# A change to a kernel

A Trainium2 kernel in Tile for eight cores. Each change is traced through the code before it is run; then its result is given, and at the end why.

## The inputs

From the reference program:

~~~python
kernel_name = 'mk_adaln_d1_jaxref_r8_4649f5'
~~~

The reference program's inputs, by name, type and shape, before any split over the cores:

~~~text
L0_attn_x: bfloat16 [4, 512, 256]
L0_attn_attn_norm_w: bfloat16 [256]
L0_attn_ffn_norm_w: bfloat16 [256]
L0_attn_w_qkv: bfloat16 [768, 256]
L0_attn_w_o: bfloat16 [256, 256]
L0_attn_w_up: bfloat16 [1024, 256]
L0_attn_w_down: bfloat16 [256, 512]
L0_ffn_Wg: bfloat16 [704, 256]
L0_ffn_Wu: bfloat16 [704, 256]
L0_ffn_Wd: bfloat16 [256, 704]
L0_ffn_Wr: bfloat16 [8, 256]
L0_ffn_Ag: bfloat16 [8, 16, 256]
L0_ffn_Bg: bfloat16 [8, 704, 16]
L0_ffn_Au: bfloat16 [8, 16, 256]
L0_ffn_Bu: bfloat16 [8, 704, 16]
L0_ffn_Ad: bfloat16 [8, 16, 704]
L0_ffn_Bd: bfloat16 [8, 256, 16]
L0_c: bfloat16 [4, 256]
L0_wmod: bfloat16 [256, 1536]
~~~

## The kernel

This version passes the check below.

~~~python
import ml_dtypes
import numpy as np
from concourse import mybir
from concourse.libnrt import PhysicalAddress, get_dma_mask_from_physical, logical_to_physical_core_id
BF = mybir.dt.bfloat16
F32 = mybir.dt.float32
F16 = mybir.dt.float16
ALU = mybir.AluOpType
ACT = mybir.ActivationFunctionType
AX = mybir.AxisListType
NEG = -1.0e30
EPS = 1e-5
def input_shard_spec():
    all8 = ("core_a", "core_b", "hbm")
    return {
        "L0_attn_w_o": (all8, None),
        "L0_attn_w_up": (all8, None),
        "L0_attn_w_down": (all8, None),
        "L0_ffn_Wg": (all8, None),
        "L0_ffn_Wu": (all8, None),
        "L0_ffn_Wd": (all8, None),
        "L0_ffn_Ag": (all8, None, None),
        "L0_ffn_Au": (all8, None, None),
        "L0_ffn_Ad": (all8, None, None),
        "L0_ffn_Bg": (None, all8, None),
        "L0_ffn_Bu": (None, all8, None),
        "L0_ffn_Bd": (None, all8, None),
        "L0_attn_x": (("core_a", "core_b"), "hbm", None),
        "L0_c": (("core_a", "core_b"), None),
    }
def _consts():
    p = np.arange(128)
    ident = np.eye(128)
    p32 = np.arange(32)
    tri = np.where(p32[None, :] > (p % 32)[:, None], NEG, 0.0)
    i32 = (p32[None, :] == (p % 32)[:, None]) * 1.0
    ones = np.ones((128, 128))
    perm = np.zeros((128, 128))
    perm[p ^ 4, p] = 1.0
    lm = [np.where(p[None, :] > (p % 32)[:, None] + 32 * ch, NEG, 0.0) for ch in range(4)]
    half = (p // 4) % 2
    inv = 1.0 / 10000.0 ** ((p % 4) * 2 / 8.0)
    ang = inv[:, None] * p[None, :]
    cos = np.cos(ang)
    sin = np.sin(ang) * np.where(half == 1, 1.0, -1.0)[:, None]
    pm = ((p[:, None] // 8) % 4 == np.arange(4)[None, :]).astype(np.float64)
    iota = np.tile(np.repeat(np.arange(8.0), 16), (128, 1))
    bfc = np.concatenate([ident, perm, tri, i32, pm, ones] + lm + [iota], 1).astype(ml_dtypes.bfloat16)
    return bfc, np.concatenate([cos, sin], 1).astype(np.float32)
def kernel(tc, ins, outs):
    nc = tc.nc
    V, S, G, T = nc.vector, nc.scalar, nc.gpsimd, nc.tensor
    out = outs[0]
    bfc, tabs = _consts()
    cb_d = nc.inline_tensor(bfc, name="cbf")
    cb2_d = nc.inline_tensor(tabs, name="cf32")
    with (
        tc.sbuf_pool(name="w", bufs=1) as W,
        tc.sbuf_pool(name="a", bufs=1) as A,
        tc.sbuf_pool(name="r", bufs=3) as R,
        tc.psum_pool(name="ps", bufs=2) as P,
        nc.allow_non_contiguous_dma(reason="small loads"),
    ):
        def wt(name, shape, dt=BF):
            return W.tile(shape, dt, name=name)
        def at(name, shape, dt=BF):
            return A.tile(shape, dt, name=name)
        ring = [3, 0, 1, 2, 4]
        def pbank(i, dt=F32):
            return P.tile([128, 512 if dt == F32 else 1024], dt, name="p%d" % i, bufs=1)
        def bank(dt=F32):
            ring.append(ring.pop(0))
            return pbank(ring[-1], dt)
        def wbank(dt=F32):
            return pbank(6, dt)
        def cbank(b, dt=F32):
            return pbank((5, 7)[b], dt)
        D = nc.sync.dma_start
        cT = wt("cT", [128, 2])
        D(out=cT[:], in_=ins["L0_c"][:, :].rearrange("o (k p) -> p (o k)", p=128))
        x_sb = wt("x_sb", [128, 2, 256])
        D(out=x_sb[:], in_=ins["L0_attn_x"][:, :, :].rearrange("o (b p) d -> p (o b) d", p=128))
        wmod = wt("wmod", [128, 2, 1536])
        wsrc = ins["L0_wmod"][:, :].rearrange("(k p) n -> p k n", p=128)
        D(out=wmod[:, :, 0:512], in_=wsrc[:, :, 0:512])
        cbf = wt("cbf", [128, 1092])
        D(out=cbf[:, 0:324], in_=cb_d[:, 0:324])
        qkv_n = wt("qkv_n", [128, 6, 256])
        qsrc = ins["L0_attn_w_qkv"][:, :].rearrange("(c p) h -> p c h", p=128)
        D(out=qkv_n[:, 0:4:2], in_=qsrc[:, 0:4:2])
        nw = wt("nw", [128, 4])
        D(out=nw[:, 0:2], in_=ins["L0_attn_attn_norm_w"][:].rearrange("(k p) -> p k", p=128))
        D(out=qkv_n[:, 1:4:2], in_=qsrc[:, 1:4:2])
        cf = wt("cf", [128, 256], F32)
        D(out=cf[:], in_=cb2_d[:, :])
        def shard(name, key, n, d, src=None):
            t = wt(name, [n, d])
            D(out=t[:], in_=ins[key][:, :] if src is None else src)
            return t
        up_n = shard("up_n", "L0_attn_w_up", 128, 256)
        wg_n = shard("wg_n", "L0_ffn_Wg", 88, 256)
        wu_n = shard("wu_n", "L0_ffn_Wu", 88, 256)
        dn_n = shard("dn_n", "L0_attn_w_down", 32, 512)
        wo_n = shard("wo_n", "L0_attn_w_o", 32, 256)
        wd_n = shard("wd_n", "L0_ffn_Wd", 32, 704)
        ad_n = shard("ad_n", "", 16, 704, ins["L0_ffn_Ad"][0, :, :])
        ag_n = shard("ag_n", "", 16, 256, ins["L0_ffn_Ag"][0, :, :])
        au_n = shard("au_n", "", 16, 256, ins["L0_ffn_Au"][0, :, :])
        lo_n = {}
        for key, n in (("Bg", 88), ("Bu", 88), ("Bd", 32)):
            lo_n[key] = wt(key + "_n", [n, 8, 16])
            D(out=lo_n[key][:], in_=ins["L0_ffn_" + key][:, :, :].rearrange("e f r -> f e r"))
        D(out=qkv_n[:, 4:6], in_=qsrc[:, 4:6])
        D(out=cbf[:, 324:1092], in_=cb_d[:, 324:1092])
        D(out=wmod[:, :, 512:1536], in_=wsrc[:, :, 512:1536])
        wr_n = wt("wr_n", [8, 256])
        D(out=wr_n[:], in_=ins["L0_ffn_Wr"][:, :])
        D(out=nw[:, 2:4], in_=ins["L0_attn_ffn_norm_w"][:].rearrange("(k p) -> p k", p=128))
        ident, perm, tri, i32 = cbf[:, 0:128], cbf[:, 128:256], cbf[:, 256:288], cbf[:, 288:320]
        ones, iota = cbf[:, 324:452], cbf[:, 964:1092]
        th = at("th", [128, 2], F32)
        sc = at("sc", [128, 2], F32)
        shi = at("shi", [128, 2], F16)
        shb = at("shb", [128, 4, 128], F16)
        idh = wt("idh", [128, 128], F16)
        nwf = wt("nwf", [128, 2], F32)
        TS = [slice(0, 128), slice(128, 256)]
        h = at("h", [128, 2, 256], F32)
        hT = at("hT", [128, 2, 256], F16)
        wqk = at("wqk", [128, 2, 2, 2, 128])
        wv = at("wv", [128, 2, 256])
        rotT = at("rotT", [128, 2, 2, 2, 128])
        xh = at("xh", [128, 2, 256], F16)
        sq = at("sq", [128, 2, 256])
        rq = at("rq", [128, 2], F32)
        dq = at("dq", [128, 2, 128], F16)
        qks = at("qks", [128, 4, 256], F32)
        xf = at("xf", [128, 2, 256], F32)
        nmr = at("nmr", [128, 2], F32)
        modrow = at("modrow", [128, 512], F32)
        W_WO, W_UP, W_DN, W_G, W_U, W_WD, W_AG, W_AU, W_AD, W_BG, W_BU, W_BD, W_N = 0, 64, 320, 448, 624, 800, 992, 1024, 1056, 1152, 1240, 1328, 1360
        FO = [0, 128, 256, 384, 512, 576]
        part = wt("part", [128, W_N])
        allw = wt("allw", [128, 8, W_N])
        def tr(pt, o, src):
            T.transpose(pt[0:src.shape[1], o:o + src.shape[0]], src, ident[0:src.shape[0], 0:src.shape[0]])
        gT = at("gT", [128, 2, 704])
        uT = at("uT", [128, 2, 704])
        arT = at("arT", [128, 2, 264])
        bgT = at("bgT", [128, 704])
        buT = at("buT", [128, 704])
        adT = at("adT", [128, 6, 128])
        gu5 = at("gu5", [128, 2, 128])
        bz5 = at("bz5", [128, 2, 128])
        pm = wt("pm", [128, 4], F32)
        hm = wt("hm", [128, 4, 128], F16)
        i32x = wt("i32x", [128, 32, 16])
        zero = wt("zero", [128, 512])
        mhalf = wt("mhalf", [128, 1], F32)
        mcol = wt("mcol", [128, 1])
        oneh = wt("oneh", [128, 128], F16)
        v9 = at("v9", [128, 2, 32, 9], F16)
        qkT = at("qkT", [128, 4, 256], F16)
        mqk = at("mqk", [128, 4, 2, 4, 128], F16)
        GR = [slice(32 * g, 32 * g + 32) for g in range(4)]
        nm = at("nm", [128, 2, 2, 4, 4])
        dg = at("dg", [128, 2, 2, 32, 16])
        pTs = [A.tile([128, 32, 128], F16, name="pT%d" % b) for b in range(2)]
        ctxT = at("ctxT", [128, 2, 256], F16)
        x2 = at("x2", [128, 2, 256], F32)
        x2T = at("x2T", [128, 2, 256], F16)
        g2 = at("g2", [128, 512], F32)
        modc = at("modc", [128, 4], F32)
        def wmov(o, n=32):
            return allw[:, :, o:o + n]
        def upw(f, kc):
            return allw[:, f, W_UP + 128 * kc:W_UP + 128 * kc + 128]
        def warm(n, rhs=None, i=6):
            pw = pbank(i)
            for _ in range(n):
                T.matmul(pw[:], lhsT=zero[:, 0:128] if rhs is None else idh[:], rhs=zero[:] if rhs is None else rhs, start=True, stop=True)
        def qk_project(c, i):
            pa = pbank(i)
            for w, o in ((wqk, 0), (rotT, 256)):
                for kc in range(2):
                    T.matmul(pa[:, o:o + 256], lhsT=w[:, c % 2, kc, c // 2], rhs=hT[:, kc], start=kc == 0, stop=kc == 1)
            return pa
        def rope(pa, c):
            t12 = R.tile([128, 2, 256], F32, name="t12", bufs=4)
            V.tensor_tensor(t12[:].rearrange("p w (b t) -> p w b t", b=2), pa[:].rearrange("p (w b t) -> p w b t", w=2, b=2),
                            cf[:].rearrange("p (w t) -> p w t", w=2).unsqueeze(2).to_broadcast([128, 2, 2, 128]), ALU.mult)
            G.tensor_tensor(qks[:, c], t12[:, 0], t12[:, 1], ALU.add)
        def scale(c):
            V.tensor_tensor(qkT[:, c], qks[:, c], prq[:, 0:256], ALU.mult)
        def mask(c, b, E):
            src = qkT[:, c, TS[b]]
            if E is not S:
                E.tensor_tensor(mqk[:, c, b], src.unsqueeze(1).to_broadcast([128, 4, 128]), hm[:], ALU.mult)
            for j in range(4 if E is S else 0):
                S.activation(mqk[:, c, b, j], src, ACT.Copy, scale=pm[:, j:j + 1])
        def pass1(dst, b, c, ch):
            n = 32 * ch + 32
            for ps in GR:
                T.matmul(dst[ps], lhsT=qkT[ps, c, b * 128 + 32 * ch:b * 128 + 32 * ch + 32], rhs=mqk[ps, 2 + c, b, :, 0:n], start=True, stop=False, skip_group_check=True)
            d4 = dst.rearrange("p (j k) -> p j k", j=4)
            for ps in GR:
                T.matmul(d4[ps, :, n - 32:n], lhsT=ident[ps, ps], rhs=tri[ps].unsqueeze(1).to_broadcast([32, 4, 32]), start=False, stop=True, skip_group_check=True)
        def scores1(b, c, banks):
            x3 = pbank(banks[0])
            pass1(x3[:], b, c, 3)
            yield x3[:], 3
            x20 = pbank(banks[1])
            pass1(x20[:, 0:384], b, c, 2)
            pass1(x20[:, 384:512], b, c, 0)
            yield x20[:, 0:384], 2
            yield x20[:, 384:512], 0
            x1 = pbank(banks[2])
            pass1(x1[:, 0:256], b, c, 1)
            yield x1[:, 0:256], 1
        def rmax(b, c, xs):
            src, ch = xs
            V.tensor_reduce(nm[:, b, c, :, ch], src.rearrange("p (j k) -> p j k", k=32 * ch + 32), AX.X, ALU.max, negate=True)
        def diag(b, c):
            V.tensor_tensor(dg[:, b, c], nm[:, b, c].rearrange("p j h -> p (j h)").unsqueeze(1).to_broadcast([128, 32, 16]), i32x[:], ALU.mult)
        def scores2(b, c, banks):
            s2 = [pbank(i) for i in banks]
            for g, ps in enumerate(GR):
                T.matmul(s2[g][:], lhsT=ones[ps], rhs=dg[ps, b, c].rearrange("p q (j h) -> p j h q", j=4), start=True, stop=False, skip_group_check=True)
            for ch in range(4):
                for g, ps in enumerate(GR):
                    T.matmul(s2[g][:].rearrange("p (j h q) -> p j h q", j=4, h=4)[:, :, ch], lhsT=cbf[ps, 452 + 128 * ch:580 + 128 * ch],
                             rhs=i32[ps].unsqueeze(1).to_broadcast([32, 4, 32]), start=False, stop=False, skip_group_check=True)
            for g, ps in enumerate(GR):
                T.matmul(s2[g][:], lhsT=qkT[ps, 2 + c, TS[b]], rhs=mqk[ps, c, b], start=False, stop=True, skip_group_check=True)
            return s2
        def exps(b, c, s2):
            for g in range(4):
                h0 = c * 16 + g * 4
                S.activation(pTs[b][:, h0:h0 + 4].rearrange("p a k -> p (a k)"), s2[g][:], ACT.Exp, scale=8 ** -0.5)
        def context_mm(b, c, cx):
            for hh in range(16 * c, 16 * c + 16):
                T.matmul(cx[:, hh * 9:hh * 9 + 9], lhsT=pTs[b][:, hh], rhs=v9[:, b, hh], start=True, stop=True)
        gab = at("gab", [128, 512], F32)
        gsg = at("gsg", [128, 512], F32)
        xg = at("xg", [128, 2, 256], F32)
        x3 = at("x3", [128, 2, 256], F32)
        aT = at("aT", [128, 4, 256], F16)
        h2T = at("h2T", [128, 2, 256], F16)
        oh = at("oh", [128, 2, 2, 128])
        ow = at("ow", [128, 2, 2, 128])
        zT = at("zT", [128, 2, 2, 128], F16)
        zm = at("zm", [128, 2, 2, 2, 128])
        mw = at("mw", [128, 2, 2, 128])
        hb = at("hb", [128, 2, 6, 128])
        hs = at("hs", [128, 2, 6, 256])
        mine = [at("mine%d" % b, [128, 256]) for b in range(2)]
        land = at("land", [128, 2, 7, 256])
        jk2 = at("jk2", [1, 1], F32)
        ga, gb = gab[:, 0:256], gab[:, 256:512]
        def gate(j):
            s = slice(256 * j, 256 * j + 256)
            V.scalar_tensor_tensor(gab[:, s], g2[:, s], -1.0, g2[:, s], ALU.mult, ALU.max)
            yield
            V.tensor_scalar(gsg[:, s], g2[:, s], 0.0, 0.5, ALU.is_ge, ALU.subtract)
            yield
            V.scalar_tensor_tensor(gab[:, s], gab[:, s], 0.5, gsg[:, s], ALU.max, ALU.mult)
            yield
        class Block:
            def __init__(self, b):
                self.b, self.ts = b, TS[b]
            def small(self, name, n=1, dt=F32):
                return at("%s%d" % (name, self.b), [128, n], dt)
            def psum(self, dt=F32):
                return cbank(self.b, dt)
            def cx(self, c, cx=None):
                self.cxt = getattr(self, "cxt", None) if cx is None else cx
                if self.cxt is None:
                    self.cxt = bank()
                context_mm(self.b, c, self.cxt)
            def cxa(self):
                self.cx(0)
            def cxb(self):
                self.cx(1)
            def rc(self):
                self.rcp = at("rc%d" % self.b, [128, 32, 1], F32)
                V.reciprocal(self.rcp[:], self.cxt[:, 0:288].rearrange("p (h d) -> p h d", d=9)[:, :, 8:9])
            def cn(self):
                self.cnt = at("cn%d" % self.b, [128, 256], F16)
                V.tensor_tensor(self.cnt[:].rearrange("p (h d) -> p h d", d=8), self.cxt[:, 0:288].rearrange("p (h d) -> p h d", d=9)[:, :, 0:8],
                                self.rcp[:].to_broadcast([128, 32, 8]), ALU.mult)
            def transposed(self, src, pt):
                for kc in range(2):
                    T.transpose(pt[:, kc * 128:kc * 128 + 128], src[:, kc * 128:kc * 128 + 128], idh[:])
                return pt
            def Tc(self):
                self.pt = self.transposed(self.cnt, self.psum(F16) if self.b else bank(F16))
            def ct(self):
                V.tensor_copy(ctxT[:, :, self.ts], self.pt[:, 0:256].rearrange("p (k t) -> p k t", k=2))
            def wo(self):
                self.po = self.psum() if self.b else bank()
                for kc in range(2):
                    T.matmul(self.po[:, 0:256], lhsT=ctxT[:, kc, self.ts], rhs=wmov(W_WO + 32 * kc), start=kc == 0, stop=kc == 1)
            def x2(self):
                V.tensor_tensor(x2[:, self.b], h[:, self.b], self.po[:, 0:256], ALU.add)
            def bn(self):
                self.st = self.small("st", 6)
                V.bn_stats(self.st[:], x2[:, self.b])
            def ag(self):
                self.mv = self.small("mv", 2)
                V.bn_aggr(self.mv[:], self.st[:])
            def ms(self):
                self.msq = self.small("msq")
                V.scalar_tensor_tensor(self.msq[:], self.mv[:, 0:1], self.mv[:, 0:1], self.mv[:, 1:2], ALU.mult, ALU.add)
            def power(self, src, name):
                ve, rs = self.small(name + "v"), self.small(name + "r")
                V.tensor_scalar(ve[:], src, EPS, None, ALU.add)
                G.tensor_tensor(rs[:], ve[:], mhalf[:], ALU.pow)
                return rs
            def pw(self):
                self.rs = self.power(self.msq[:], "pa")
            def hn(self):
                self.hnt = at("hna%d" % self.b, [128, 256], F16)
                V.tensor_scalar(self.hnt[:], x2[:, self.b], self.rs[:], None, ALU.mult)
            def T(self):
                self.pt = self.transposed(self.hnt, self.psum(F16))
            def xT(self):
                for kc in range(2):
                    V.tensor_scalar(x2T[:, kc, self.ts], self.pt[:, kc * 128:kc * 128 + 128], nwf[:, kc:kc + 1], None, ALU.mult)
            def G(self):
                G.tensor_tensor(xg[:, self.b], x2[:, self.b], ga, ALU.mult)
                G.tensor_tensor(xg[:, self.b], xg[:, self.b], x_sb[:, self.b], ALU.add)
            def U(self, f):
                pg = bank()
                for o, fo in ((0, f), (128, 4 + f)):
                    for kc in range(2):
                        T.matmul(pg[:, o:o + 128], lhsT=upw(fo, kc), rhs=x2T[:, kc, self.ts], start=kc == 0, stop=kc == 1)
                sg = R.tile([128, 128], F32, name="slu", bufs=4)
                S.activation(sg[:], pg[:, 0:128], ACT.Silu)
                self.up = getattr(self, "up", {})
                self.up[f] = sg, pg
            def a(self, f):
                sg, pg = self.up[f]
                V.scalar_tensor_tensor(aT[:, f, self.ts], sg[:], 2.0 ** -6, pg[:, 128:256], ALU.mult, ALU.mult)
            def W(self):
                self.pd = self.psum()
                for f in range(4):
                    T.matmul(self.pd[:, 0:256], lhsT=aT[:, f, self.ts], rhs=wmov(W_DN + 32 * f), start=f == 0, stop=f == 3)
            def t(self):
                self.t3 = at("t3%d" % self.b, [128, 256], F32)
                V.scalar_tensor_tensor(self.t3[:], self.pd[:, 0:256], 64.0, ga, ALU.mult, ALU.mult)
            def x(self):
                V.tensor_tensor(x3[:, self.b], self.t3[:], xg[:, self.b], ALU.add)
            def n(self):
                self.st = self.small("st2", 6)
                V.bn_stats(self.st[:], x3[:, self.b])
            def g(self):
                self.mv = self.small("mv2", 2)
                V.bn_aggr(self.mv[:], self.st[:])
            def p(self):
                self.rs = self.power(self.mv[:, 1:2], "pb")
            def h(self):
                self.hnt = at("hnb%d" % self.b, [128, 256], F16)
                V.tensor_scalar(self.hnt[:], x3[:, self.b], self.mv[:, 0:1], self.rs[:], ALU.subtract, ALU.mult)
            def E(self):
                for kc in range(2):
                    V.tensor_scalar(h2T[:, kc, self.ts], self.pt[:, kc * 128:kc * 128 + 128], modc[:, 2 + kc:3 + kc], modc[:, kc:kc + 1], ALU.mult, ALU.add)
            def L(self):
                self.pl = self.psum()
                for kc in range(2):
                    T.matmul(self.pl[:, 0:8], lhsT=h2T[:, kc, self.ts], rhs=arT[:, kc, 256:264], start=kc == 0, stop=kc == 1)
                pz = bank()
                for i in range(2):
                    for kc in range(2):
                        T.matmul(pz[:, i * 128:i * 128 + 128], lhsT=arT[:, kc, i * 128:i * 128 + 128], rhs=h2T[:, kc, self.ts], start=kc == 0, stop=kc == 1)
                S.copy(zT[:, self.b].rearrange("p a b -> p (a b)"), pz[:, 0:256])
            def m(self):
                self.m8 = self.small("m8", 8)
                V.max(self.m8[:], self.pl[:, 0:8])
            def i(self):
                self.ix = self.small("ix", 8, mybir.dt.uint32)
                V.max_index(self.ix[:], self.m8[:], self.pl[:, 0:8])
            def f(self):
                self.ixf = self.small("ixf", 8)
                V.tensor_copy(self.ixf[:], self.ix[:])
            def o(self):
                for k in range(2):
                    V.tensor_scalar(oh[:, self.b, k], iota, self.ixf[:, k:k + 1], None, ALU.is_equal)
            def P(self):
                self.pm1 = self.psum()
                for k in range(2):
                    T.matmul(self.pm1[:, k * 128:k * 128 + 128], lhsT=oh[:, self.b, k], rhs=ident, start=True, stop=True)
            def z(self):
                V.tensor_tensor(zm[:, self.b], self.pm1[:, 0:256].rearrange("p (k t) -> p k t", k=2).unsqueeze(1).to_broadcast([128, 2, 2, 128]),
                                zT[:, self.b].unsqueeze(2).to_broadcast([128, 2, 2, 128]), ALU.mult)
            def ra(self):
                self.d8 = self.small("d8", 8)
                V.tensor_scalar(self.d8[:], self.m8[:], self.m8[:, 0:1], None, ALU.subtract)
            def rt(self):
                self.t8 = self.small("t8", 8)
                S.activation(self.t8[:], self.d8[:], ACT.Tanh, scale=0.5)
            def rb(self):
                self.u8, self.v8 = self.small("u8", 8), self.small("v8", 8)
                G.tensor_scalar(self.u8[:], self.t8[:], -1.0, 1.0, ALU.mult, ALU.add)
                G.tensor_scalar(self.v8[:], self.t8[:], 1.0, None, ALU.add)
            def rd(self):
                V.reciprocal(self.u8[:], self.u8[:])
            def re(self):
                self.s4 = self.small("s4", 4)
                G.tensor_tensor(self.v8[:], self.v8[:], self.u8[:], ALU.mult)
                G.tensor_tensor(self.s4[:], self.v8[:, 0:4], self.v8[:, 4:8], ALU.add)
                G.tensor_tensor(self.s4[:, 0:2], self.s4[:, 0:2], self.s4[:, 2:4], ALU.add)
                G.tensor_tensor(self.s4[:, 2:3], self.s4[:, 0:1], self.s4[:, 1:2], ALU.add)
            def rf(self):
                V.reciprocal(self.s4[:, 3:4], self.s4[:, 2:3])
            def rg(self):
                G.tensor_scalar(self.v8[:, 0:2], self.v8[:, 0:2], self.s4[:, 3:4], None, ALU.mult)
            def rh(self):
                for k in range(2):
                    V.tensor_scalar(ow[:, self.b, k], iota, self.ixf[:, k:k + 1], self.v8[:, k:k + 1], ALU.is_equal, ALU.mult)
            def R(self):
                pm2 = wbank()
                for k in range(2):
                    T.matmul(pm2[:, k * 128:k * 128 + 128], lhsT=ow[:, self.b, k], rhs=ident, start=True, stop=True)
                S.copy(mw[:, self.b].rearrange("p a b -> p (a b)"), pm2[:, 0:256])
            def H(self):
                self.pt = self.transposed(self.hnt, self.psum(F16))
        NP = [slice(0, 128)] * 5 + [slice(64, 128)]
        def moe(b):
            st, pend = {}, {}
            def base(f):
                n = NP[f]
                b16 = R.tile([128, 2, 128], F16, name="b16", bufs=4)
                pb = bank()
                if f < 5:
                    fs = slice(f * 128, f * 128 + 128)
                    for i, w in enumerate((gT, uT)):
                        for kc in range(2):
                            T.matmul(pb[:, i * 128:i * 128 + 128], lhsT=w[:, kc, fs], rhs=h2T[:, kc, TS[b]], start=kc == 0, stop=kc == 1)
                    S.copy(b16[:].rearrange("p a b -> p (a b)"), pb[:, 0:256])
                    gate, up = pb[:, 0:128], pb[:, 128:256]
                else:
                    for kc in range(2):
                        T.matmul(pb[:, 0:128], lhsT=gu5[:, kc], rhs=h2T[:, kc, TS[b]], start=kc == 0, stop=kc == 1)
                    S.copy(b16[:, 0], pb[:, 0:128])
                    gate, up = pb[0:64, 0:128], pb[64:128, 0:128]
                sg = R.tile([128, 128], F32, name="slu", bufs=4)
                S.activation(sg[n], gate, ACT.Silu)
                st[f] = b16
                pend[f] = lambda: V.tensor_tensor(hb[n, b, f], sg[n], up, ALU.mult)
            def slots(f):
                n = NP[f]
                b16 = st[f]
                pk = bank()
                zr = [zm[:, b, i].rearrange("p k t -> p (k t)") for i in range(2)]
                if f < 5:
                    fs = slice(f * 128, f * 128 + 128)
                    for i, lb in enumerate((bgT, buT)):
                        sl = pk[:, 256 * i:256 * i + 256]
                        T.matmul(sl, lhsT=lb[:, fs], rhs=zr[i], start=True, stop=False)
                        T.matmul(sl, lhsT=idh[:], rhs=b16[:, i].unsqueeze(1).to_broadcast([128, 2, 128]), start=False, stop=True)
                    gate, up = pk[:, 0:256], pk[:, 256:512]
                else:
                    for i in range(2):
                        T.matmul(pk[:, 0:256], lhsT=bz5[:, i], rhs=zr[i], start=i == 0, stop=False)
                    T.matmul(pk[:, 0:256], lhsT=idh[:], rhs=b16[:, 0].unsqueeze(1).to_broadcast([128, 2, 128]), start=False, stop=True)
                    gate, up = pk[0:64, 0:256], pk[64:128, 0:256]
                sk = R.tile([128, 256], F32, name="slk")
                S.activation(sk[n], gate, ACT.Silu)
                pend[f + 8] = lambda: V.tensor_tensor(hs[n, b, f], sk[n], up, ALU.mult)
            acc = []
            def down(f):
                n = NP[f]
                if not acc:
                    acc.append(cbank(b))
                    T.matmul(acc[0][:], lhsT=zero[:, 0:128], rhs=wmod[:, 0, 0:512], start=True, stop=False, skip_group_check=True)
                T.matmul(acc[0][:, 0:256], lhsT=adT[n, f], rhs=hs[n, b, f], start=False, stop=f == 4, skip_group_check=True)
                T.matmul(acc[0][:, 256:512], lhsT=hb[n, b, f], rhs=allw[n, :, W_WD + 32 * f:W_WD + 32 * f + 32], start=False, stop=False, skip_group_check=True)
            def tail():
                pzd, pf = acc[0][:, 0:256], acc[0][:, 256:512]
                zd = R.tile([128, 2, 128], BF, name="zd")
                V.tensor_tensor(zd[:].rearrange("p a b -> p (a b)"), pzd, mw[:, b].rearrange("p a b -> p (a b)"), ALU.mult)
                yield
                for k in range(2):
                    T.matmul(pf, lhsT=zd[:, k], rhs=wmov(W_BD), start=False, stop=k == 1, skip_group_check=True)
                yield
                t = R.tile([128, 256], F32, name="t3")
                V.tensor_tensor(t[:], pf, gb, ALU.mult)
                V.tensor_tensor(mine[b][:], t[:], x3[:, b], ALU.add)
                yield
            return dict(B=base, S=slots, D=down, hb=lambda f: pend[f](), hs=lambda f: pend[f + 8](), tail=tail())
        ET = mybir.EngineType
        with tc.manual_schedule(engines={ET.Activation, ET.DVE, ET.Pool, ET.PE}):
            V.memset(zero[:], 0.0)
            G.memset(mhalf[:], -0.5)
            G.memset(v9[:], 1.0)
            G.memset(bz5[:], 0.0)
            G.memset(mcol[:], 1.0 / 256)
            G.memset(oneh[:], 1.0)
            warm(7, None, 7)
            S.activation(th[:], cT[:], ACT.Tanh, scale=0.5)
            mv = [at("mvx%d" % b, [128, 2], F32) for b in range(2)]
            st = [at("stx%d" % b, [128, 6], F32) for b in range(2)]
            ve, rs, vq = (at(n, [128, 2], F32) for n in ("vex", "rsx", "vq"))
            V.tensor_scalar(sc[:], th[:], 1.0, 0.5, ALU.add, ALU.mult)
            V.bn_stats(st[0][:], x_sb[:, 0])
            V.tensor_tensor(sc[:], sc[:], cT[:], ALU.mult)
            V.bn_stats(st[1][:], x_sb[:, 1])
            V.tensor_copy(shi[:], sc[:])
            for b in range(2):
                V.bn_aggr(mv[b][:], st[b][:])
            for b in range(2):
                V.tensor_scalar(ve[:, b:b + 1], mv[b][:, 1:2], EPS, None, ALU.add)
                G.tensor_tensor(rs[:, b:b + 1], ve[:, b:b + 1], mhalf[:], ALU.pow)
            V.tensor_copy(idh[:], ident)
            cols = pbank(4)
            for n in (1, 0):
                for kc in range(2):
                    for i in range(2):
                        T.matmul(cols[:, 2 * n + kc:2 * n + kc + 1], lhsT=wmod[:, i, n * 256 + kc * 128:n * 256 + kc * 128 + 128], rhs=shi[:, i:i + 1], start=i == 0, stop=i == 1)
            warm(2, None, 7)
            am, sm, aw, sw = (at(n, [128, 2], F32) for n in ("am", "sm", "aw", "sw"))
            S.activation(am[:], cols[:, 2:4], ACT.Copy, bias=1.0)
            S.copy(sm[:], cols[:, 0:2])
            V.tensor_scalar(xh[:, 0], x_sb[:, 0], mv[0][:, 0:1], rs[:, 0:1], ALU.subtract, ALU.mult)
            V.scalar_tensor_tensor(aw[:], cols[:, 2:4], 1.0, nw[:, 0:2], ALU.add, ALU.mult)
            V.tensor_tensor(sw[:], cols[:, 0:2], nw[:, 0:2], ALU.mult)
            V.tensor_scalar(xh[:, 1], x_sb[:, 1], mv[1][:, 0:1], rs[:, 1:2], ALU.subtract, ALU.mult)
            def w_transposes(e, i):
                pq, pr = pbank(i, BF), pbank(i + 1)
                for kc in range(2):
                    for w in range(2):
                        o = kc * 256 + w * 128
                        T.transpose(pq[:, o:o + 128], qkv_n[:, e + 2 * w, kc * 128:kc * 128 + 128], ident)
                for kc in range(2):
                    for w in range(2):
                        o = kc * 256 + w * 128
                        T.matmul(pr[:, o:o + 128], lhsT=qkv_n[:, e + 2 * w, kc * 128:kc * 128 + 128], rhs=perm, start=True, stop=True)
                return pq, pr
            def w_evacuate(e, pq, pr):
                S.copy(wqk[:, e].rearrange("p k w n -> p (k w n)"), pq[:, 0:512])
                S.copy(rotT[:, e].rearrange("p k w n -> p (k w n)"), pr[:])
            wA = w_transposes(0, 0)
            px = pbank(5, F16)
            for b in range(2):
                for kc in range(2):
                    T.transpose(px[:, kc * 256 + b * 128:kc * 256 + b * 128 + 128], xh[:, b, kc * 128:kc * 128 + 128], idh[:])
            wB = w_transposes(1, 2)
            w_evacuate(0, *wA)
            for kc in range(2):
                S.activation(sq[:, kc], px[:, kc * 256:kc * 256 + 256], ACT.Square, scale=am[:, kc:kc + 1], bias=sm[:, kc:kc + 1])
            w_evacuate(1, *wB)
            for kc in range(2):
                V.tensor_scalar(hT[:, kc], px[:, kc * 256:kc * 256 + 256], aw[:, kc:kc + 1], sw[:, kc:kc + 1], ALU.mult, ALU.add)
            G.tensor_copy(hm[:], cbf[:, 320:324].unsqueeze(2).to_broadcast([128, 4, 128]))
            G.tensor_copy(i32x[:], i32.unsqueeze(2).to_broadcast([128, 32, 16]))
            G.tensor_copy(pm[:], cbf[:, 320:324])
            pA = pbank(7, BF)
            for kc in range(2):
                ks = slice(kc * 128, kc * 128 + 128)
                tr(pA, W_WO + 32 * kc, wo_n[:, ks])
                tr(pA, W_UP + 128 * kc, up_n[:, ks])
                tr(pA, W_G + 88 * kc, wg_n[:, ks])
                tr(pA, W_U + 88 * kc, wu_n[:, ks])
            for f in range(4):
                tr(pA, W_DN + 32 * f, dn_n[:, f * 128:f * 128 + 128])
            pa0 = qk_project(0, 5)
            pms = pbank(4)
            for b in range(2):
                for kc in range(2):
                    T.matmul(pms[:, b:b + 1], lhsT=sq[:, kc, TS[b]], rhs=mcol[:], start=kc == 0, stop=kc == 1)
            V.tensor_scalar(vq[:], pms[:, 0:2], EPS, None, ALU.add)
            G.tensor_tensor(rq[:], vq[:], mhalf[:].to_broadcast([128, 2]), ALU.pow)
            pa2 = qk_project(2, 6)
            rope(pa0, 0)
            rope(pa2, 2)
            S.copy(part[:, 0:W_WD], pA[:, 0:W_WD])
            for b in range(2):
                V.tensor_scalar(dq[:, b], idh[:], rq[:, b:b + 1], None, ALU.mult)
            pa3 = qk_project(3, 7)
            prq = pbank(4)
            T.matmul(prq[:, 0:256], lhsT=oneh[:], rhs=dq[:].rearrange("p b t -> p (b t)"), start=True, stop=True)
            rope(pa3, 3)
            pB = pbank(2, BF)
            for f in range(6):
                tr(pB, W_WD - 800 + 32 * f, wd_n[:, FO[f]:FO[f] + 128])
                tr(pB, W_AD - 800 + 16 * f, ad_n[:, FO[f]:FO[f] + 128])
            for kc in range(2):
                ks = slice(kc * 128, kc * 128 + 128)
                tr(pB, W_AG - 800 + 16 * kc, ag_n[:, ks])
                tr(pB, W_AU - 800 + 16 * kc, au_n[:, ks])
            for key, o in (("Bg", W_BG), ("Bu", W_BU), ("Bd", W_BD)):
                tr(pB, o - 800, lo_n[key][:].rearrange("p e r -> p (e r)"))
            S.copy(part[:, W_WD:W_BG], pB[:, 0:W_BG - 800])
            S.activation(part[:, W_BG:W_N], pB[:, W_BG - 800:W_N - 800], ACT.Copy, scale=2.0)
            gather = tc.collective(replica_groups=[list(range(8))], shared_outs=[allw[:]], sems=1)
            cc = gather.__enter__()
            (recv,) = cc.sems
            cc.remote_dma_broadcast_einops(allw[:], part[:], remote_sem=recv, repeat="R p f -> S p R f")
            scale(0)
            scale(2)
            mask(2, 0, V)
            pa1 = qk_project(1, 5)
            m00 = list(scores1(0, 0, (0, 1, 2)))
            mask(0, 0, S)
            rope(pa1, 1)
            scale(3)
            mask(3, 0, G)
            mask(2, 1, G)
            mask(3, 1, G)
            mask(0, 1, G)
            rmax(0, 0, m00[0])
            rmax(0, 0, m00[1])
            scale(1)
            rmax(0, 0, m00[2])
            rmax(0, 0, m00[3])
            diag(0, 0)
            pvt = pbank(3, BF)
            for kc in range(2):
                for c in range(2):
                    T.transpose(pvt[:, kc * 256 + c * 128:kc * 256 + c * 128 + 128], qkv_n[:, 4 + c, kc * 128:kc * 128 + 128], ident)
            S.copy(wv[:].rearrange("p k n -> p (k n)"), pvt[:, 0:512])
            mask(1, 0, S)
            pv = pbank(3)
            for b in range(2):
                for kc in range(2):
                    T.matmul(pv[:, 256 * b:256 * b + 256], lhsT=hT[:, kc, TS[b]], rhs=wv[:, kc], start=kc == 0, stop=kc == 1)
                S.activation(v9[:, b, :, 0:8], pv[:, 256 * b:256 * b + 256].rearrange("p (h d) -> p h d", d=8), ACT.Copy, scale=rq[:, b:b + 1])
            m01 = list(scores1(0, 1, (7, 6, 5)))
            s00 = scores2(0, 0, (3, 0, 1, 2))
            for x in m01:
                rmax(0, 1, x)
            diag(0, 1)
            exps(0, 0, s00)
            m10 = scores1(1, 0, (3, 0, 1))
            xs = [next(m10) for _ in range(3)]
            s01 = scores2(0, 1, (4, 7, 6, 5))
            xs += list(m10)
            for x in xs:
                rmax(1, 0, x)
            diag(1, 0)
            exps(0, 1, s01)
            for k in range(2):
                G.tensor_copy(shb[:, k], shi[:, k:k + 1].to_broadcast([128, 128]))
            pmod = pbank(2)
            for o in (256, 0):
                for i in range(2):
                    T.matmul(pmod[:, o:o + 256], lhsT=shb[:, i], rhs=wmod[:, i, o:o + 256], start=i == 0, stop=i == 1)
            S.activation(modrow[:, 256:512], pmod[:, 256:512], ACT.Copy, bias=1.0)
            S.copy(modrow[:, 0:256], pmod[:, 0:256])
            mask(1, 1, G)
            for b in range(2):
                V.scalar_tensor_tensor(nmr[:, b:b + 1], mv[b][:, 0:1], -1.0, rs[:, b:b + 1], ALU.mult, ALU.mult)
                S.activation(xf[:, b], x_sb[:, b], ACT.Identity, scale=rs[:, b:b + 1], bias=nmr[:, b:b + 1])
                G.tensor_tensor(h[:, b], xf[:, b], modrow[:, 256:512], ALU.mult)
                G.tensor_tensor(h[:, b], h[:, b], modrow[:, 0:256], ALU.add)
            cc.wait_inc(recv, 16, acquire=[allw[:]])
            gather.__exit__(None, None, None)
            m11 = scores1(1, 1, (4, 7, 6))
            xs = [next(m11) for _ in range(3)]
            s10 = scores2(1, 0, (2, 3, 0, 1))
            xs += list(m11)
            for x in xs:
                rmax(1, 1, x)
            diag(1, 1)
            exps(1, 0, s10)
            blocks = [Block(0), Block(1)]
            blocks[0].cx(0, pbank(5))
            blocks[0].cx(1)
            s11 = scores2(1, 1, (2, 4, 7, 6))
            exps(1, 1, s11)
            G.tensor_tensor(sc[:], sc[:], shi[:], ALU.subtract)
            for k in range(2):
                G.tensor_copy(shb[:, 2 + k], sc[:, k:k + 1].to_broadcast([128, 128]))
            G.tensor_copy(nwf[:], nw[:, 2:4])
            for dst, o, n in ((arT[:, :, 0:128], W_AG, 16), (arT[:, :, 128:256], W_AU, 16)):
                for kc in range(2):
                    G.tensor_copy(dst[:, kc].rearrange("p (r f) -> p r f", r=8), allw[:, :, o + n * kc:o + n * kc + n])
            for kc in range(2):
                D(out=gT[:, kc].rearrange("p (r f) -> p r f", r=8), in_=allw[:, :, W_G + 88 * kc:W_G + 88 * kc + 88])
                D(out=uT[:, kc].rearrange("p (r f) -> p r f", r=8), in_=allw[:, :, W_U + 88 * kc:W_U + 88 * kc + 88])
            for dst, o in ((bgT, W_BG), (buT, W_BU)):
                D(out=dst[:].rearrange("p (r f) -> p r f", r=8), in_=allw[:, :, o:o + 88])
            for i, (o, ob) in enumerate(((W_G, W_BG), (W_U, W_BU))):
                D(out=gu5[:, :, 64 * i:64 * i + 64], in_=allw[:, 7, o:o + 176].rearrange("p (k f) -> p k f", k=2)[:, :, 24:88])
                D(out=bz5[:, i, 64 * i:64 * i + 64], in_=allw[:, 7, ob + 24:ob + 88])
            G.tensor_copy(adT[:].rearrange("p f (r e) -> p r f e", r=8), allw[:, :, W_AD:W_AD + 96].rearrange("p r (f e) -> p r f e", f=6))
            def pgates():
                pg = bank()
                for j, o in enumerate((512, 1280)):
                    for i in range(4):
                        T.matmul(pg[:, 256 * j:256 * j + 256], lhsT=shb[:, i], rhs=wmod[:, i % 2, o:o + 256], start=i == 0, stop=i == 3)
                S.activation(g2[:], pg[:], ACT.Copy, scale=2.0)
                S.activation(jk2[:], g2[0:1, 0:1], ACT.Silu)
            def misc():
                mc = wbank()
                for j, n in enumerate((3, 4)):
                    for kc in range(2):
                        for i in range(2):
                            T.matmul(mc[:, 2 * j + kc:2 * j + kc + 1], lhsT=wmod[:, i, n * 256 + kc * 128:n * 256 + kc * 128 + 128],
                                     rhs=shi[:, i:i + 1], start=i == 0, stop=i == 1)
                for kc in range(2):
                    T.matmul(mc[:, 8 + 8 * kc:16 + 8 * kc], lhsT=wr_n[:, kc * 128:kc * 128 + 128], rhs=ident[0:8, 0:8], start=True, stop=True)
                S.copy(modc[:, 0:2], mc[:, 0:2])
                S.activation(modc[:, 2:4], mc[:, 2:4], ACT.Copy, bias=1.0)
                S.copy(arT[:, :, 256:264], mc[:, 8:24].rearrange("p (k e) -> p k e", k=2))
            script = """
                rc.0 cn.0 Tc.0 ct.0 wo.0 cxa.1 x2.0 bn.0 ag.0 ms.0 pw.0 pg cxb.1 rc.1 cn.1 hn.0 Tc.1 T.0 ct.1 xT.0 wo.1 k0 k0 k0 G.0 x2.1
                U0.0 U1.0 U2.0 U3.0 bn.1 a0.0 a1.0 a2.0 ag.1 a3.0 ms.1 pw.1 G.1 misc W.0 t.0 hn.1 T.1 W2 x.0 n.0 g.0 xT.1 p.0 k1 U0.1 U1.1 U2.1 U3.1
                k1 h.0 H.0 W3 a0.1 k1 E.0 a1.1 a2.1 a3.1 L.0 m.0 B50 W.1 i.0 B00 f.0 o.0 P.0 t.1 ra.0 b50 x.1 z.0 b00
                n.1 B10 S50 g.1 b10 p.1 rt.0 rb.0 B20 S00 s50 b20 rd.0 B30 S10 D50 re.0 h.1 s00 H.1 b30 S20 D00 E.1 s10 B40 L.1 s20 rf.0 rg.0 b40 S30 D10 m.1 rh.0 i.1
                s30 f.1 ra.1 B51 S40 D20 R.0 o.1 P.1 b51 s40 rt.1 rb.1 B01 z.1 b01 D30 rd.1 re.1 B11 S51 b11 s51 D40 B21 S01 rf.1 rg.1 t0 b21 s01 t0 S11 rh.1 B31 D51 b31
                s11 t0 S21 B41 D01 R.1 b41 s21 S31 D11 s31 S41 D21 s41 D31 D41 t1 t1 t1"""
            ms = [moe(0), moe(1)]
            gates = [gate(0), gate(1)]
            warmers = [(2, pTs[1][:, 12:16].rearrange("p a k -> p (a k)")), (5, pTs[1][:, 28:32].rearrange("p a k -> p (a k)")),
                       (5, aT[:, 3, TS[0]].unsqueeze(1).to_broadcast([128, 4, 128])),
                       (2, x2T[:, 1, TS[0]].unsqueeze(1).to_broadcast([128, 4, 128]))]
            for w in script.split():
                if "." in w:
                    name, b = w.split(".")
                    if name[-1].isdigit() and name[0] in "Ua":
                        getattr(blocks[int(b)], name[0])(int(name[1]))
                    else:
                        getattr(blocks[int(b)], name)()
                elif w == "misc":
                    misc()
                elif w == "pg":
                    pgates()
                elif w[0] == "k":
                    next(gates[int(w[1])])
                elif w[0] == "W":
                    warm(*warmers[int(w[1])])
                elif w[0] == "t":
                    next(ms[int(w[1])]["tail"])
                else:
                    ms[int(w[2])][{"b": "hb", "s": "hs"}.get(w[0], w[0])](int(w[1]))
        dst = out[:, :, :].rearrange("b (h k p) d -> p (b h) k d", h=2, k=2)
        def chip(arm):
            first = arm.logical - arm.logical % 8
            return [logical_to_physical_core_id(first + r, arm.node_id_4, trn_type="TRN2") for r in range(8)]
        with tc.collective(replica_groups=[list(range(8))], shared_outs=[land[:]], sems=2) as cc:
            for b in range(2):
                for arm in tc.SwitchCoreId([mybir.EngineType.Pool, mybir.EngineType.SP]):
                    rank, phys = arm.logical % 8, chip(arm)
                    if rank:
                        pa = PhysicalAddress.from_phys(phys[0], node_id=arm.node_id_4)
                        cc.remote_dma(land[:, b, rank - 1, :], mine[b][:], remote_sem=cc.sems[b], pid=pa.pnc, routing_id=pa.rid,
                                      dma_engine_mask=get_dma_mask_from_physical(phys[rank], phys[0]))
                    else:
                        if b == 0:
                            cc.wait_entry_barrier(synchronizes=[land[:, 0]])
                        nc.sync.dma_start(out=dst[:, 0, b, :], in_=mine[b][:])
                        n = sum(bin(get_dma_mask_from_physical(phys[r], phys[0])).count("1") for r in range(1, 8))
                        cc.wait_inc(cc.sems[b], n, acquire=[land[:, b]])
                        nc.sync.dma_start(out=dst[:, 1:8, b, :], in_=land[:, b])
~~~

## The check

Each version is built for the chip and then run in the instruction-level simulator with its race detector on. The run must end, and the outputs must be finite and agree with the reference within bounds. A version can fail by a data race, a semaphore race, a deadlock, NaN or inf, wrong values, a read of memory that it has not written, or a refusal by the build. The simulator fills memory that was never written with NaN and refuses most reads of bytes that still belong to an earlier tile. Tile gives a tile its slot at its first write; tiles of one tag take their slots in the order in which the code first writes them, while other ready work may be reordered; a deadlock over slots is found when the kernel is built.

## Change 1, to the kernel above

~~~diff
--- before.py
+++ after.py
@@ -93,19 +93,15 @@
         D(out=qkv_n[:, 1:4:2], in_=qsrc[:, 1:4:2])
         cf = wt("cf", [128, 256], F32)
         D(out=cf[:], in_=cb2_d[:, :])
-        def shard(name, key, n, d, src=None):
+        def shard(name, key, n, d, src=None, E=nc.sync):
             t = wt(name, [n, d])
-            D(out=t[:], in_=ins[key][:, :] if src is None else src)
+            E.dma_start(out=t[:], in_=ins[key][:, :] if src is None else src)
             return t
         up_n = shard("up_n", "L0_attn_w_up", 128, 256)
         wg_n = shard("wg_n", "L0_ffn_Wg", 88, 256)
         wu_n = shard("wu_n", "L0_ffn_Wu", 88, 256)
         dn_n = shard("dn_n", "L0_attn_w_down", 32, 512)
-        wo_n = shard("wo_n", "L0_attn_w_o", 32, 256)
         wd_n = shard("wd_n", "L0_ffn_Wd", 32, 704)
-        ad_n = shard("ad_n", "", 16, 704, ins["L0_ffn_Ad"][0, :, :])
-        ag_n = shard("ag_n", "", 16, 256, ins["L0_ffn_Ag"][0, :, :])
-        au_n = shard("au_n", "", 16, 256, ins["L0_ffn_Au"][0, :, :])
         lo_n = {}
         for key, n in (("Bg", 88), ("Bu", 88), ("Bd", 32)):
             lo_n[key] = wt(key + "_n", [n, 8, 16])
@@ -498,6 +494,10 @@
             G.memset(oneh[:], 1.0)
             warm(7, None, 7)
             S.activation(th[:], cT[:], ACT.Tanh, scale=0.5)
+            wo_n = shard("wo_n", "L0_attn_w_o", 32, 256, None, nc.scalar)
+            ad_n = shard("ad_n", "", 16, 704, ins["L0_ffn_Ad"][0, :, :], nc.scalar)
+            ag_n = shard("ag_n", "", 16, 256, ins["L0_ffn_Ag"][0, :, :], nc.scalar)
+            au_n = shard("au_n", "", 16, 256, ins["L0_ffn_Au"][0, :, :], nc.scalar)
             mv = [at("mvx%d" % b, [128, 2], F32) for b in range(2)]
             st = [at("stx%d" % b, [128, 6], F32) for b in range(2)]
             ve, rs, vq = (at(n, [128, 2], F32) for n in ("vex", "rsx", "vq"))
@@ -536,24 +536,25 @@
                         o = kc * 256 + w * 128
                         T.matmul(pr[:, o:o + 128], lhsT=qkv_n[:, e + 2 * w, kc * 128:kc * 128 + 128], rhs=perm, start=True, stop=True)
                 return pq, pr
-            def w_evacuate(e, pq, pr):
-                S.copy(wqk[:, e].rearrange("p k w n -> p (k w n)"), pq[:, 0:512])
-                S.copy(rotT[:, e].rearrange("p k w n -> p (k w n)"), pr[:])
             wA = w_transposes(0, 0)
-            px = pbank(5, F16)
-            for b in range(2):
-                for kc in range(2):
-                    T.transpose(px[:, kc * 256 + b * 128:kc * 256 + b * 128 + 128], xh[:, b, kc * 128:kc * 128 + 128], idh[:])
+            px = [pbank(5, F16), pbank(6, F16)]
+            for b in range(2):
+                for kc in range(2):
+                    T.transpose(px[kc][:, b * 128:b * 128 + 128], xh[:, b, kc * 128:kc * 128 + 128], idh[:])
             wB = w_transposes(1, 2)
-            w_evacuate(0, *wA)
+            S.copy(wqk[:, 0].rearrange("p k w n -> p (k w n)"), wA[0][:, 0:512])
             for kc in range(2):
-                S.activation(sq[:, kc], px[:, kc * 256:kc * 256 + 256], ACT.Square, scale=am[:, kc:kc + 1], bias=sm[:, kc:kc + 1])
-            w_evacuate(1, *wB)
-            for kc in range(2):
-                V.tensor_scalar(hT[:, kc], px[:, kc * 256:kc * 256 + 256], aw[:, kc:kc + 1], sw[:, kc:kc + 1], ALU.mult, ALU.add)
+                S.activation(sq[:, kc], px[kc][:, 0:256], ACT.Square, scale=am[:, kc:kc + 1], bias=sm[:, kc:kc + 1])
+            for kc in (1, 0):
+                V.tensor_scalar(hT[:, kc], px[kc][:, 0:256], aw[:, kc:kc + 1], sw[:, kc:kc + 1], ALU.mult, ALU.add)
+            V.tensor_copy(rotT[:, 0].rearrange("p k w n -> p (k w n)"), wA[1][:])
+            S.copy(wqk[:, 1].rearrange("p k w n -> p (k w n)"), wB[0][:, 0:512])
+            S.copy(rotT[:, 1].rearrange("p k w n -> p (k w n)"), wB[1][:])
             G.tensor_copy(hm[:], cbf[:, 320:324].unsqueeze(2).to_broadcast([128, 4, 128]))
             G.tensor_copy(i32x[:], i32.unsqueeze(2).to_broadcast([128, 32, 16]))
             G.tensor_copy(pm[:], cbf[:, 320:324])
+            for k in range(2):
+                G.tensor_copy(shb[:, k], shi[:, k:k + 1].to_broadcast([128, 128]))
             pA = pbank(7, BF)
             for kc in range(2):
                 ks = slice(kc * 128, kc * 128 + 128)
@@ -576,10 +577,12 @@
             S.copy(part[:, 0:W_WD], pA[:, 0:W_WD])
             for b in range(2):
                 V.tensor_scalar(dq[:, b], idh[:], rq[:, b:b + 1], None, ALU.mult)
-            pa3 = qk_project(3, 7)
-            prq = pbank(4)
-            T.matmul(prq[:, 0:256], lhsT=oneh[:], rhs=dq[:].rearrange("p b t -> p (b t)"), start=True, stop=True)
-            rope(pa3, 3)
+            pmod = pbank(0)
+            for o in (256, 0):
+                for i in range(2):
+                    T.matmul(pmod[:, o:o + 256], lhsT=shb[:, i], rhs=wmod[:, i, o:o + 256], start=i == 0, stop=i == 1)
+            S.activation(modrow[:, 256:512], pmod[:, 256:512], ACT.Copy, bias=1.0)
+            S.copy(modrow[:, 0:256], pmod[:, 0:256])
             pB = pbank(2, BF)
             for f in range(6):
                 tr(pB, W_WD - 800 + 32 * f, wd_n[:, FO[f]:FO[f] + 128])
@@ -592,6 +595,20 @@
                 tr(pB, o - 800, lo_n[key][:].rearrange("p e r -> p (e r)"))
             S.copy(part[:, W_WD:W_BG], pB[:, 0:W_BG - 800])
             S.activation(part[:, W_BG:W_N], pB[:, W_BG - 800:W_N - 800], ACT.Copy, scale=2.0)
+            pa3 = qk_project(3, 7)
+            prq = pbank(4)
+            T.matmul(prq[:, 0:256], lhsT=oneh[:], rhs=dq[:].rearrange("p b t -> p (b t)"), start=True, stop=True)
+            rope(pa3, 3)
+            pvt = pbank(1, BF)
+            for kc in range(2):
+                for c in range(2):
+                    T.transpose(pvt[:, kc * 256 + c * 128:kc * 256 + c * 128 + 128], qkv_n[:, 4 + c, kc * 128:kc * 128 + 128], ident)
+            S.copy(wv[:].rearrange("p k n -> p (k n)"), pvt[:, 0:512])
+            pv = pbank(1)
+            for b in range(2):
+                for kc in range(2):
+                    T.matmul(pv[:, 256 * b:256 * b + 256], lhsT=hT[:, kc, TS[b]], rhs=wv[:, kc], start=kc == 0, stop=kc == 1)
+                S.activation(v9[:, b, :, 0:8], pv[:, 256 * b:256 * b + 256].rearrange("p (h d) -> p h d", d=8), ACT.Copy, scale=rq[:, b:b + 1])
             gather = tc.collective(replica_groups=[list(range(8))], shared_outs=[allw[:]], sems=1)
             cc = gather.__enter__()
             (recv,) = cc.sems
@@ -602,6 +619,9 @@
             pa1 = qk_project(1, 5)
             m00 = list(scores1(0, 0, (0, 1, 2)))
             mask(0, 0, S)
+            for b in range(2):
+                V.scalar_tensor_tensor(nmr[:, b:b + 1], mv[b][:, 0:1], -1.0, rs[:, b:b + 1], ALU.mult, ALU.mult)
+                S.activation(xf[:, b], x_sb[:, b], ACT.Identity, scale=rs[:, b:b + 1], bias=nmr[:, b:b + 1])
             rope(pa1, 1)
             scale(3)
             mask(3, 0, G)
@@ -611,20 +631,10 @@
             rmax(0, 0, m00[0])
             rmax(0, 0, m00[1])
             scale(1)
+            mask(1, 0, S)
             rmax(0, 0, m00[2])
             rmax(0, 0, m00[3])
             diag(0, 0)
-            pvt = pbank(3, BF)
-            for kc in range(2):
-                for c in range(2):
-                    T.transpose(pvt[:, kc * 256 + c * 128:kc * 256 + c * 128 + 128], qkv_n[:, 4 + c, kc * 128:kc * 128 + 128], ident)
-            S.copy(wv[:].rearrange("p k n -> p (k n)"), pvt[:, 0:512])
-            mask(1, 0, S)
-            pv = pbank(3)
-            for b in range(2):
-                for kc in range(2):
-                    T.matmul(pv[:, 256 * b:256 * b + 256], lhsT=hT[:, kc, TS[b]], rhs=wv[:, kc], start=kc == 0, stop=kc == 1)
-                S.activation(v9[:, b, :, 0:8], pv[:, 256 * b:256 * b + 256].rearrange("p (h d) -> p h d", d=8), ACT.Copy, scale=rq[:, b:b + 1])
             m01 = list(scores1(0, 1, (7, 6, 5)))
             s00 = scores2(0, 0, (3, 0, 1, 2))
             for x in m01:
@@ -639,18 +649,8 @@
                 rmax(1, 0, x)
             diag(1, 0)
             exps(0, 1, s01)
-            for k in range(2):
-                G.tensor_copy(shb[:, k], shi[:, k:k + 1].to_broadcast([128, 128]))
-            pmod = pbank(2)
-            for o in (256, 0):
-                for i in range(2):
-                    T.matmul(pmod[:, o:o + 256], lhsT=shb[:, i], rhs=wmod[:, i, o:o + 256], start=i == 0, stop=i == 1)
-            S.activation(modrow[:, 256:512], pmod[:, 256:512], ACT.Copy, bias=1.0)
-            S.copy(modrow[:, 0:256], pmod[:, 0:256])
             mask(1, 1, G)
             for b in range(2):
-                V.scalar_tensor_tensor(nmr[:, b:b + 1], mv[b][:, 0:1], -1.0, rs[:, b:b + 1], ALU.mult, ALU.mult)
-                S.activation(xf[:, b], x_sb[:, b], ACT.Identity, scale=rs[:, b:b + 1], bias=nmr[:, b:b + 1])
                 G.tensor_tensor(h[:, b], xf[:, b], modrow[:, 256:512], ALU.mult)
                 G.tensor_tensor(h[:, b], h[:, b], modrow[:, 0:256], ALU.add)
             cc.wait_inc(recv, 16, acquire=[allw[:]])
@@ -668,6 +668,7 @@
             blocks[0].cx(1)
             s11 = scores2(1, 1, (2, 4, 7, 6))
             exps(1, 1, s11)
+            S.activation(jk2[:], pTs[1][0:1, 31, 127:128], ACT.Silu)
             G.tensor_tensor(sc[:], sc[:], shi[:], ALU.subtract)
             for k in range(2):
                 G.tensor_copy(shb[:, 2 + k], sc[:, k:k + 1].to_broadcast([128, 128]))
@@ -690,7 +691,6 @@
                     for i in range(4):
                         T.matmul(pg[:, 256 * j:256 * j + 256], lhsT=shb[:, i], rhs=wmod[:, i % 2, o:o + 256], start=i == 0, stop=i == 3)
                 S.activation(g2[:], pg[:], ACT.Copy, scale=2.0)
-                S.activation(jk2[:], g2[0:1, 0:1], ACT.Silu)
             def misc():
                 mc = wbank()
                 for j, n in enumerate((3, 4)):
~~~

### Trace

1. The diff, hunk by hunk.
 - `shard` gains `E=nc.sync`. The loads of `wo_n`, `ad_n`, `ag_n` and `au_n` leave the SP list and go inside the schedule, after `S.activation(th...)`, on `nc.scalar`.
 - `px` becomes two F16 tiles, banks 5 and 6. `w_evacuate` is dissolved: `wqk` and `rotT[:, 1]` stay on S, `rotT[:, 0]` goes to V, and the `hT` loop runs (1, 0).
 - The `shb[:, 0:2]` copies move up on G.
 - `pmod` moves from bank 2 to bank 0, ahead of `pB`.
 - `pa3`, `prq` and `rope(pa3, 3)` move after `part` is filled.
 - `pvt` and `pv` move from bank 3 to bank 1, before the gather.
 - `nmr` and `xf` move after `mask(0, 0, S)`, and `mask(1, 0, S)` moves after `scale(1)`.
 - `jk2` now reads `pTs[1][0:1, 31, 127:128]` after `exps(1, 1, s11)`.

2. The loads on the scalar queue. Are the names bound before use? `wo_n` is bound after `th`; its first reader is `tr(pA, W_WO + 32 * kc, wo_n[:, ks])`, and `ad_n`, `ag_n`, `au_n` are first read in the `pB` block. Both come later. The shapes [32,256], [16,704] and [16,256] are unchanged. ACT is one of the HWDGE issuers in the Trainium skill's DMA page, and these are plain same-dtype copies. Completion is not FIFO per issuing engine by that page, and on either queue the PE read needs a semaphore wait for the load itself; Tile derives one from the write of `wo_n`. The loads depend on no other instruction's data, and `tanh` ahead of them waits only for `cT`. No loop of waits arises.

3. `px` in two banks. The transposes write `px[kc][:, b * 128:b * 128 + 128]`: for b=0 columns 0:128 and for b=1 columns 128:256, of both banks. The readers take `px[kc][:, 0:256]`, all written. Input, identity and output are all F16, and the column counts are even with unit step, so 2-byte transpose pairs land in place. S reads px[0] and px[1] for `sq`, V reads px[1] and px[0] for `hT`. Could both read one bank at once? The two readers touch the same tile, and Tile serializes a same-bank pair of engines, S first in code order. Closed for banks 5 and 6 alike.

4. `V.tensor_copy(rotT[:, 0]..., wA[1][:])` reads fp32 bank 1, 512 columns, and writes bf16 SBUF: legal for VectorE. Both operands have 512 elements. `wA[1]` is `pr`, whose four products fill columns 0:512. `rotT[:, 0]` is read by `qk_project(0, 5)` and `qk_project(2, 6)`, both later. `rotT[:, 1]` and `wqk[:, 1]` are read by c=3 and c=1, later too.

5. Slots: every tag `p%d` has one buffer, so a tile whose first write precedes, in fixed order, a read of its predecessor would deadlock if that read depends on this write or on work behind it. Each bank in code order:
 - Bank 0: `pq` A (S copy), then `pmod` (two S reads), then m00's x3, then s00[1]. m00 comes after the `modrow` copies.
 - Bank 1: `pr` A (V copy), `pvt` (S copy to `wv`), `pv` (two `v9` activations), m00's x20, s00[2], then m10's x1. Each read stands before the next tile.
 - Bank 2: `pq` B, `pB` (two S reads), m00's x1 (read by `rmax(0, 0, m00[3])`), s00[3], s10[0]. Removing `pmod` from here leaves s10 behind `exps(0, 0, s00)`, which is earlier.
 - Bank 3: `pr` B (S copy to `rotT[:, 1]`), s00[0], m10's x3.
 - Bank 4: `cols`, `pms` (read by `vq`), `prq`, s01[0]. All four `scale` calls precede s01.
 - Bank 5: px[0], `pa0`, `pa1`, m01's x1. `sq`/`hT`, then `rope(pa0, 0)`, then `rope(pa1, 1)` come in between.
 - Bank 6: px[1], `pa2`, m01's x20. `rope(pa2, 2)` is earlier.
 - Bank 7: warm tiles, `pA`, `pa3`, m01's x3. `S.copy(part[:, 0:W_WD]...)` precedes `pa3`, and `rope(pa3, 3)` precedes m01.
 No bank is taken before its readers have been written down.

6. Is there a cycle across engines in the new order? PE at `pa0` needs hT and both weight halves: V issues hT1, hT0 and rotT0, and these need only PE work from step 3. PE at `pms` needs `sq` from S; S's queue there is wqk0, sq0, sq1, wqk1, rotT1, all fed by earlier PE work. G's `rq` needs `vq` on V, which follows rotT0. `dq` needs `rq`; `prq` needs `dq`. S then runs `part`, `modrow`, `part`, `wv`, `v9`; each waits on PE instructions written earlier. Every wait points backwards, so it cannot close a loop.

7. `pmod` inputs: `shb[:, 0:2]` is written by G after `pm`, from `shi`, which V wrote near the start. The rhs is `wmod[:, i, o:o + 256]` with o=256 and 0, inside the first load 0:512. The o=256 group ends before o=0 begins, so the second start flag clears bits no open group needs. Later `shb[:, 2 + k]` touches the other half only, and `sc` is still reduced by `shi` just before it.

8. `pvt`/`pv`: `qkv_n[:, 4:6]` comes by its own SP load, waited on as data. `hT` is complete, `rq` precedes, and G's memset of `v9` to 1.0 precedes the write of columns 0:8, keeping column 8 at 1. For b=0 S reads 0:256 while PE wants 256:512 of the same bank: same tile, same bank, serialized. The second start does not alter the first half's data.

9. `nmr`/`xf`: `mv`, `rs` and `x_sb` are all written much earlier, by V, G and DMA. V's `nmr` is issued before S's `xf` in code. `h` on G still follows both `modrow` and `xf`. `mask(1, 0, S)` reads `qkT[:, 1]` after `scale(1)`, and its first consumer is s01, later. `mqk[:, 1, 0]` has no other writer.

10. `jk2`: `exps(1, 1, ...)` for g=3 writes heads 28..31 in full, so element [0, 31, 127] exists and is finite in 0..1 scale. The output is unused. The Silu table load is placed ahead of an activation that needs it, so moving it alters timing only; the gate's `g2` copy stays.

11. The gather: `part` columns 0:800, 800:1152 and 1152:1360 are all written before the broadcast, as its source. `wait_inc(recv, 16...)` is untouched, and none of the moved code reads `allw` before it.

12. Weighing: except for the unused `jk2`, arithmetic and operands are the same values, reordered or moved to another engine, queue or bank. The riskiest new access is `pmod` in bank 0 between `pq` and m00's x3; it is closed by `S.copy(modrow[:, 0:256], pmod[:, 0:256])` standing before `scores1(0, 0, (0, 1, 2))`. Next is the ACT-queue loads, closed by the tracked writes of `wo_n` and its fellows. No fault was found; the forecast is a pass.

Verdict before the run: it passes the check (chance of passing: 90 in 100).

### Result

The version passed the check.

## Why change 1 passed

A near version read memory that it had not written, or went out of bounds:

~~~text
concourse.bass_interp.WorkerFailure: Worker process crashed during simulation: 1 (exit code 1), 2 (exit code 1), 3 (exit code 1), 4 (exit code 1), 5 (exit code 1), 6 (exit code 1), 7 (exit code 1), 8 (exit code 1)
Worker 1 raised RuntimeError: Attempt to read data for sbuf tensor qkT_180 (id: 59) accessed memory that's uninitialized
(The other workers' errors are in this exception's `raised`, and on stderr.)
~~~

From that version to this one:

~~~diff
--- before.py
+++ after.py
@@ -620,5 +620,4 @@
             m00 = list(scores1(0, 0, (0, 1, 2)))
             mask(0, 0, S)
-            mask(1, 0, S)
             for b in range(2):
                 V.scalar_tensor_tensor(nmr[:, b:b + 1], mv[b][:, 0:1], -1.0, rs[:, b:b + 1], ALU.mult, ALU.mult)
@@ -633,4 +632,5 @@
             rmax(0, 0, m00[1])
             scale(1)
+            mask(1, 0, S)
             rmax(0, 0, m00[2])
             rmax(0, 0, m00[3])
~~~

`mask(1, 0, S)` is the access most easily broken here. It moves from behind the `wv` copy to a place near the top of the attention section, and it reads `qkT[:, 1, TS[0]]`. The only writer of `qkT[:, 1]` is `scale(1)`, on V. This version keeps `scale(1)` on the line before `mask(1, 0, S)`, so the read has an earlier writer for Tile to make it wait on.

The near version differs only in that line's place: it stood after `mask(0, 0, S)`, ahead of `rope(pa1, 1)` and `scale(1)`. By then only `scale(0)` and `scale(2)` had written `qkT`, so column block 1 was untouched. Its run stopped with "Attempt to read data for sbuf tensor qkT_180 ... uninitialized". The message names the tensor, not the instruction; since that line is all that differs from the version that passes, and its slice has no earlier writer there, `mask(1, 0, S)` is the reader.

The deciding rule comes from the code and the message: a read written before its writer has nothing to wait for, and the simulator refuses most reads of unwritten bytes, this one among them. The consumer of the masked block, `scores2(0, 1, (4, 7, 6, 5))`, still comes later. The other moves also hold: `pmod` in bank 0 is read by both `modrow` copies before `scores1(0, 0, (0, 1, 2))` takes that bank.

The trace in hindsight. Step 9 decided it: it puts `mask(1, 0, S)` after `scale(1)` and before s01. The bank orders that step 5 lists hold on recount, but bank 0's list leaves out m10's x20 tile, which follows `exps(0, 0, s00)` and so is also safe.

Step 6 is false in "these need only PE work from step 3": `hT` also needs `aw` and `sw`, and shares its `px` banks with S's `sq` reads, while `rotT[:, 0]` reads `wA[1]`, filled before `px`. Each of those producers still stands earlier, so the conclusion holds.

Step 10 has no support for "finite in 0..1": `nm` is bf16, so the subtracted maximum is rounded and an exponential may slightly exceed 1; finiteness is what matters for the unused `jk2`.

The pass settles the ACT-queue loads and bank reuse for the simulator only; chip timing is not run.

To carry over. When a read such as `mask(1, 0, S)` is moved earlier in a manually ordered kernel, check that the write of the very slice it reads, here `scale(1)` for `qkT[:, 1]`, still stands before it; writes to other slices of the tensor do not cover it.
